# A change to a kernel

A Trainium2 kernel in Tile for eight cores. Each change is traced through the code before it is run; then its result is given, and at the end why.

## The inputs

From the reference program:

~~~python
kernel_name = 'mk_cond_seq_d1_seqx_r2_440f1b'
~~~

The reference program's inputs, by name, type and shape, before any split over the cores:

~~~text
x: bfloat16 [8, 512, 576]
cond_1152: bfloat16 [8, 576]
L0_cond_qkv_w: bfloat16 [576, 1728]
L0_cond_qkv_b: bfloat16 [1728]
L0_cond_out_w: bfloat16 [576, 576]
L0_cond_out_b: bfloat16 [576]
L0_cond_w1: bfloat16 [576, 2304]
L0_cond_b1: bfloat16 [2304]
L0_cond_w2: bfloat16 [2304, 576]
L0_cond_b2: bfloat16 [576]
L0_cond_ada_w: bfloat16 [576, 3456]
L0_cond_ada_b: bfloat16 [3456]
~~~

## The kernel

This version passes the check below.

~~~python
import contextlib
from concourse import bass, mybir
from concourse.masks import make_identity
from concourse.libnrt import PhysicalAddress
from concourse.replica_groups import get_dma_mask_from_physical, logical_to_physical_core_id
BF = mybir.dt.bfloat16
F32 = mybir.dt.float32
I32 = mybir.dt.int32
AX = mybir.AxisListType.X
ACT = mybir.ActivationFunctionType
ALU = mybir.AluOpType
B, T, D, H, HD, E = 8, 512, 576, 16, 36, 4
F = E * D
EPS = 1e-6
KC = [(112 * i, 112) for i in range(4)] + [(448, 128)]
NT = T // 128
NM = F // 128
LIMIT = 70.0 * 6.0
def input_shard_spec():
    ax = ("core_a", "core_b", "hbm")
    return {"x": (ax, None, None), "cond_1152": (ax, None)}
def kernel(tc, ins, outs):
    nc = tc.nc
    x, c = ins["x"], ins["cond_1152"]
    qkv_w, qkv_b = ins["L0_cond_qkv_w"], ins["L0_cond_qkv_b"]
    out_w, out_b = ins["L0_cond_out_w"], ins["L0_cond_out_b"]
    w1, b1 = ins["L0_cond_w1"], ins["L0_cond_b1"]
    w2, b2 = ins["L0_cond_w2"], ins["L0_cond_b2"]
    ada_w, ada_b = ins["L0_cond_ada_w"], ins["L0_cond_ada_b"]
    out = outs[0]
    def row_ap(src, offset, dims):
        a = src[:].copy()
        return bass.AP(tensor=a.tensor, offset=a.offset + offset, ap=[list(d) for d in dims])
    with (
        tc.sbuf_pool(name="w", bufs=1) as wp,
        tc.sbuf_pool(name="act", bufs=1) as ap_,
        tc.sbuf_pool(name="p", bufs=5) as pp,
        tc.sbuf_pool(name="tmp", bufs=2) as tp,
        tc.tile_pool(name="dram", bufs=1, space=bass.MemoryType.DRAM) as dp,
        contextlib.ExitStack() as banks,
    ):
        def psum(ns, np_):
            banks.close()
            return (
                banks.enter_context(tc.psum_pool(name="ps_s", bufs=ns, reuse_waits="tile")),
                banks.enter_context(tc.psum_pool(name="ps_p", bufs=np_, reuse_waits="tile")),
            )
        pss, psp = psum(2, 4)
        identf = wp.tile([128, 128], F32, name="identf")
        make_identity(nc, identf[:])
        nc.scalar.preload_act_table_set("natural_log_exp_and_others")
        zero = wp.tile([128, T], BF, name="zero")
        nc.vector.memset(zero[:], 0.0)
        vec1 = wp.tile([32, 128], BF, name="vec1")
        vec2 = wp.tile([64, 128], BF, name="vec2")
        nc.vector.memset(vec1[:], 0.0)
        nc.vector.memset(vec2[:], 0.0)
        xt = wp.tile([128, NT, D], BF, name="xt")
        ada01 = wp.tile([128, 5, 2 * D], BF, name="ada01", tag="ada01")
        ada25 = wp.tile([128, 5, 4 * D], BF, name="ada25", tag="big")
        wqkv = wp.tile([128, 5, 3 * D], BF, name="wqkv", tag="wqkv")
        wo = wp.tile([128, 5, D], BF, name="wo")
        w1s = wp.tile([128, 5, F], BF, name="w1s")
        w2s = wp.tile([128, NM, D], BF, name="w2s")
        b2r = wp.tile([128, D], BF, name="b2r")
        bg = wp.tile([128, 4, 144], BF, name="bg")
        def load_kc(dst, src, c0, c1, eng, d0=None):
            e0 = c0 if d0 is None else d0
            e1 = e0 + c1 - c0
            eng.dma_start(out=dst[:112, 0:4, e0:e1], in_=src[0:448, c0:c1].rearrange("(k p) c -> p k c", p=112))
            eng.dma_start(out=dst[:, 4, e0:e1], in_=src[448:576, c0:c1])
        xv = x[0].rearrange("(p t) d -> p t d", t=NT)
        nc.sync.dma_start(out=xt[:, 0:2, :], in_=xv[:, 0:2, :])
        nc.sync.dma_start(out=xt[:, 2:4, :], in_=xv[:, 2:4, :])
        nc.scalar.dma_start(out=vec1[10:15, :], in_=row_ap(c, 0, [(112, 5), (1, 128)]))
        nc.sync.dma_start(out=vec1[0:10, :], in_=row_ap(ada_b, 0, [(D, 2), (112, 5), (1, 128)]))
        load_kc(ada01, ada_w, 0, 2 * D, nc.sync)
        for n in range(2):
            nc.gpsimd.dma_start(
                out=vec2[33 + 4 * n : 37 + 4 * n, :].rearrange("j (g d) -> j g d", g=4),
                in_=row_ap(qkv_b, n * D, [(144, 4), (36, 4), (1, 32)]),
            )
        qb = wp.tile([33, 2 * D], BF, name="qb")
        nc.gpsimd.dma_start(out=qb[32:33, :], in_=row_ap(qkv_b, 0, [(2 * D, 1), (1, 2 * D)]))
        nc.gpsimd.dma_start(out=vec2[0:18, :], in_=row_ap(b1, 0, [(128, NM), (1, 128)]))
        nc.gpsimd.dma_start(out=vec2[18:23, :], in_=row_ap(qkv_b, 2 * D, [(112, 5), (1, 128)]))
        for c0, c1 in ((0, 288), (D, D + 288), (288, D), (D + 288, 2 * D), (2 * D, 3 * D)):
            load_kc(wqkv, qkv_w, c0, c1, nc.sync)
        load_kc(ada25, ada_w, 2 * D, 6 * D, nc.sync, 0)
        for g in range(4):
            nc.sync.dma_start(out=bg[32 * g : 32 * g + 32], in_=row_ap(ada_b, 2 * D + 144 * g, [(0, 32), (D, 4), (1, 144)]))
        load_kc(wo, out_w, 0, D, nc.sync)
        nc.sync.dma_start(out=wo[112:113, 0, :], in_=row_ap(out_b, 0, [(D, 1), (1, D)]))
        nc.sync.dma_start(out=b2r[:], in_=row_ap(b2, 0, [(0, 128), (1, D)]))
        w2v = w2[:, :].rearrange("(k p) c -> p k c", p=128)
        def load_w2(a, b):
            nc.sync.dma_start(out=w2s[:, a:b, :], in_=w2v[:, a:b, :])
        load_w2(0, NM)
        load_kc(w1s, w1, 0, F, nc.sync)
        ident = wp.tile([128, 128], BF, name="ident")
        gm = wp.tile([128, 4], F32, name="gm")
        jm = wp.tile([128, 4], F32, name="jm")
        sm = wp.tile([128, 4], F32, name="sm")
        qm = wp.tile([128, 1], F32, name="qm")
        perm = wp.tile([128, 128], BF, name="perm")
        ones = wp.tile([128, 1], F32, name="ones")
        nhalf = wp.tile([128, 1], F32, name="nhalf")
        epsb = wp.tile([128, 1], F32, name="epsb")
        vT1 = wp.tile([128, 32], F32, name="vT1")
        vT2 = wp.tile([128, 64], F32, name="vT2")
        yT = ap_.tile([128, 5, T], BF, name="yT", tag="yT")
        qT = ap_.tile([128, 5, T], BF, name="qT", tag="qT")
        kT = ap_.tile([128, 8, T], BF, name="kT", tag="kT")
        V = ap_.tile([128, NT, H, HD + 1], BF, name="V", tag="V")
        qam = wp.tile([128, 5], F32, name="qam")
        kam = wp.tile([128, 5], F32, name="kam")
        wx = wp.tile([128, 5, 128], BF, name="wx")
        xb = ap_.tile([128, NT, D], F32, name="xb")
        scb = wp.tile([128, 5, 32], BF, name="scb")
        b2m = wp.tile([128, D], F32, name="b2m")
        attn = ap_.tile([128, NT, H, HD], BF, name="attn")
        atn = attn[:].rearrange("p t h d -> p t (h d)")
        x2 = ap_.tile([128, NT, D], F32, name="x2")
        aT = ap_.tile([128, 5, T], BF, name="aT")
        y2T = ap_.tile([128, 5, T], BF, name="y2T", tag="yT")
        ET = mybir.EngineType
        order = lambda: tc.manual_schedule(engines={ET.PE, ET.Activation, ET.DVE, ET.Pool})
        def mods_rows(ms, dt, eng):
            ps = psp.tile([128, 2, 144], F32, name="mrow_ps", tag="p")
            for kk, (k0, kn) in enumerate(KC):
                for g in range(4):
                    mov = ada25[:kn, kk, :].rearrange("p (m c) -> p m c", m=4)[:, ms, 144 * g : 144 * g + 144]
                    nc.tensor.matmul(ps[32 * g : 32 * g + 32], scb[:kn, kk, :], mov, start=kk == 0, stop=kk == 4)
            r = wp.tile([128, 2, 144], dt, name=f"mrow{dt}")
            nc.vector.tensor_add(r[:], ps[:], bg[:, ms, :])
            d = dp.tile([2, 4, 144], dt, name=f"mrow_d{dt}")
            eng.dma_start(out=d[:].rearrange("n g c -> g n c"), in_=r[:].rearrange("(g r) n c -> g r n c", g=4)[:, 0])
            return d
        def ln_stats(src, name):
            st = tp.tile([128, 2, 6], F32, name=name + "_st")
            for hf in range(2):
                nc.vector.bn_stats(st[:, hf, :], src[:, hf * 288 : hf * 288 + 288])
            mv = tp.tile([128, 2], F32, name=name + "_mv")
            nc.vector.bn_aggr(mv[:], st[:])
            return mv
        def ln_norm(src, t, mv, rs, name):
            xn = ap_.tile([128, D], BF, name=f"{name}_xn{t}", tag=f"xn{t}")
            nc.vector.tensor_scalar(xn[:], src, mv[:, 0:1], rs[:], ALU.subtract, ALU.mult)
            return xn
        def affine(eng, dst, src, mul, add):
            if eng == 0:
                nc.vector.tensor_scalar(dst, src, mul, add, ALU.mult, ALU.add)
            else:
                nc.scalar.activation(dst, src, ACT.Identity, bias=add, scale=mul)
        with order():
            nc.gpsimd.memset(ones[:], 1.0)
            nc.gpsimd.memset(nhalf[:], -0.5)
            nc.gpsimd.memset(epsb[:], EPS)
            for n in range(2):
                nc.gpsimd.tensor_copy(
                    vec2[32:33, :].rearrange("p (g n j d) -> p n g j d", g=4, n=2, j=4)[:, n],
                    qb[32:33, n * D : n * D + D].rearrange("p (j g d) -> p g j d", j=4, g=4)[:, :, :, 32:36],
                )
            nc.vector.tensor_copy(ident[:], identf[:])
            nc.vector.reduce_sum(gm[:], identf[:].rearrange("p (g r) -> p g r", g=4), axis=AX)
            for j in range(4):
                nc.vector.reduce_sum(jm[:, j : j + 1], identf[:].rearrange("p (g r) -> p g r", g=4)[:, :, 4 * j : 4 * j + 4], axis=mybir.AxisListType.XY)
            nc.vector.reduce_sum(sm[:], identf[:].rearrange("p (g r) -> p r g", g=4)[:, 16:20, :], axis=AX)
            nc.vector.reduce_sum(qm[:], jm[:], axis=AX)
            mvs, rss, xns = [], [], []
            ypair = [[None, None], [None, None]]
            qps = pss.tile([128, 2, T], F32, name="qps", tag="s")
            kps = pss.tile([128, 2, T], F32, name="kps", tag="s")
            qps = [qps[:, j, :] for j in range(2)]
            kps = [kps[:, j, :] for j in range(2)]
            def warm(n):
                for _ in range(n):
                    nc.tensor.matmul(qps[0], zero[:, 0:128], zero[:], start=True, stop=True)
            def ln1_rs(t):
                lv = tp.tile([128, 1], F32, name=f"lv{t}")
                nc.scalar.activation(lv[:], mvs[t][:, 1:2], ACT.Ln, bias=epsb[:])
                rs = tp.tile([128, 1], F32, name=f"rs{t}")
                nc.scalar.activation(rs[:], lv[:], ACT.Exp, scale=-0.5)
                rss.append(rs)
            def ln1_T(t, xn):
                if t % 2 == 0:
                    ypair[t // 2] = [psp.tile([128, 4, 256], BF, name=f"yps{t}{j}", tag="p") for j in range(2)]
                for kk, (k0, kn) in enumerate(KC):
                    nc.tensor.transpose(ypair[t // 2][kk % 2][:kn, kk // 2, t % 2 * 128 : t % 2 * 128 + 128], xn[:, k0 : k0 + kn], ident[:])
            m01_ps = [kps[1][:, 0:10]] * 2
            m01 = wp.tile([128, 10], F32, name="m01")
            def m01_mm(a, b):
                for ci in range(a, b):
                    c0 = KC[ci][0]
                    for kk, (k0, kn) in enumerate(KC):
                        for n in range(2):
                            nc.tensor.matmul(
                                m01_ps[ci][:, 2 * ci + n : 2 * ci + n + 1], ada01[:kn, kk, n * D + c0 : n * D + c0 + 128], sc[:kn, kk : kk + 1],
                                start=ci in (0, 2) and kk == 0 and n == 0, stop=kk == 4, skip_group_check=True,
                            )
            def m01_add(a, b):
                cs = slice(2 * a, 2 * b)
                bias = vT1[:, 0:10].rearrange("p (n c) -> p c n", n=2)[:, a:b, :]
                nc.vector.tensor_add(m01[:, cs].rearrange("p (c n) -> p c n", n=2), m01_ps[a][:, cs].rearrange("p (c n) -> p c n", n=2), bias)
            def y_evac(half, kks):
                for kk in kks:
                    kn = KC[kk][1]
                    affine(kk % 2, yT[:kn, kk, half * 256 : half * 256 + 256], ypair[half][kk % 2][:kn, kk // 2, :], m01[:kn, 2 * kk + 1 : 2 * kk + 2], m01[:kn, 2 * kk : 2 * kk + 1])
            warm(6)
            v_ps = psp.tile([128, 32], BF, name="v_ps", tag="p")
            nc.tensor.transpose(v_ps[:], vec1[:], ident[:32, :32])
            warm(5)
            mvs.append(ln_stats(xt[:, 0, :], "ln10"))
            nc.vector.tensor_copy(vT1[:], v_ps[:])
            nc.vector.tensor_scalar_add(vT1[:, 5:10], vT1[:, 5:10], 1.0)
            cT = vT1[:, 10:15]
            sig = wp.tile([128, 5], F32, name="sig")
            nc.scalar.activation(sig[:], cT, ACT.Exp, scale=-1.0)
            ln1_rs(0)
            mvs.append(ln_stats(xt[:, 1, :], "ln11"))
            ln1_rs(1)
            nc.vector.tensor_scalar_add(sig[:], sig[:], 1.0)
            nc.vector.reciprocal(sig[:], sig[:])
            xns.append(ln_norm(xt[:, 0, :], 0, mvs[0], rss[0], "ln1"))
            ln1_T(0, xns[0])
            sc = wp.tile([128, 5], BF, name="sc")
            nc.vector.tensor_mul(sc[:], sig[:], cT)
            xns.append(ln_norm(xt[:, 1, :], 1, mvs[1], rss[1], "ln1"))
            ln1_T(1, xns[1])
            warm(1)
            mvs.append(ln_stats(xt[:, 2, :], "ln12"))
            ln1_rs(2)
            mvs.append(ln_stats(xt[:, 3, :], "ln13"))
            ln1_rs(3)
            m01_mm(0, 2)
            m01_add(0, 2)
            y_evac(0, (0, 1))
            m01_ps += [psp.tile([128, 10], F32, name="m01b_ps", tag="p")] * 3
            m01_mm(2, 5)
            m01_add(2, 5)
            y_evac(0, (2, 3, 4))
            xns.append(ln_norm(xt[:, 2, :], 2, mvs[2], rss[2], "ln1"))
            xns.append(ln_norm(xt[:, 3, :], 3, mvs[3], rss[3], "ln1"))
            def heads_mm(ps, col, kk, cols, a=0):
                kn = KC[kk][1]
                for g in range(4):
                    c0 = col + HD * g
                    nc.tensor.matmul(ps[32 * g : 32 * g + 32, cols], wqkv[:kn, kk, c0 : c0 + 32], yT[:kn, kk, a + cols.start : a + cols.stop], start=kk == 0, stop=kk == 4)
            def qk_half(half, cols, pss_):
                for kk in range(5):
                    for col, ps in zip(cols, pss_):
                        heads_mm(ps, col, kk, slice(half * 256, half * 256 + 256))
            qk_half(0, (0, 144), qps)
            ln1_T(2, xns[2])
            ln1_T(3, xns[3])
            y_evac(1, range(5))
            qk_half(0, (D, D + 144), kps)
            v2_ps = psp.tile([128, 64], BF, name="v2_ps", tag="p")
            nc.tensor.transpose(v2_ps[:], vec2[:], ident[:64, :64])
            nc.vector.tensor_copy(vT2[:], v2_ps[:])
            qk_half(1, (0, 144), qps)
            qk_half(1, (D, D + 144), kps)
            nc.gpsimd.memset(perm[:], 0.0)
            pv4 = perm[:].rearrange("p (g r) -> p g r", g=4)
            nc.gpsimd.tensor_copy(pv4[:, :, 0:16], identf[:].rearrange("p (g r) -> p g r", g=4)[:, :, 16:32])
            for n in range(2):
                for kk, (k0, kn) in enumerate(KC):
                    nc.gpsimd.tensor_copy(
                        wx[:kn, kk, :].rearrange("p (g n j d) -> p n g j d", g=4, n=2, j=4)[:, n],
                        wqkv[:kn, kk, n * D : n * D + D].rearrange("p (j g d) -> p g j d", j=4, g=4)[:, :, :, 32:36],
                    )
            nc.gpsimd.memset(V[:, :, :, HD : HD + 1], 1.0)
            nc.gpsimd.tensor_copy(scb[:], sc[:].unsqueeze(2).broadcast_to([128, 5, 32]))
            nc.gpsimd.memset(aT[96:128, 0, :], 1.0)
            def proj(lhs_of):
                ps = psp.tile([128, T], F32, name="proj", tag="p")
                for kk, (k0, kn) in enumerate(KC):
                    nc.tensor.matmul(ps[:], lhs_of(kk, kn), yT[:kn, kk, :], start=kk == 0, stop=kk == 4)
                return ps
            def absmax(dst, src):
                nc.vector.tensor_reduce(dst, src, AX, ALU.max, apply_absolute_value=True)
            def qk_tile(k, j, ps, eng, a=0, b=T):
                dst, bias = (kT if k else qT)[:, j, :], vT2[:, 33 + 4 * k + j : 34 + 4 * k + j]
                if eng:
                    nc.scalar.activation(dst[:, a:b], ps, ACT.Identity, bias=bias)
                else:
                    nc.vector.tensor_scalar_add(dst[:, a:b], ps, bias)
                if b == T:
                    absmax((kam if k else qam)[:, j : j + 1], dst)
            def qk_piece(k, j, a=0, b=T):
                ps = psp.tile([128, b - a], F32, name="hproj", tag="p")
                for kk in range(5):
                    heads_mm(ps, k * D + 144 * j, kk, slice(0, b - a), a)
                qk_tile(k, j, ps[:], 0, a, b)
            exm = wp.tile([128, 1], BF, name="exm")
            qk = wp.tile([128, 5], F32, name="qk")
            ex = wp.tile([128, T], BF, name="ex")
            kx = wp.tile([128, T], BF, name="kx")
            def extras():
                ps = proj(lambda kk, kn: wx[:kn, kk, :])
                nc.scalar.activation(ex[:], ps[:], ACT.Identity, bias=vT2[:, 32:33])
                absmax(exm[:], ex[:])
            def extras_k():
                ps = psp.tile([128, T], F32, name="kxps", tag="p")
                nc.tensor.matmul(ps[:], perm[:], ex[:], start=True, stop=True)
                nc.scalar.copy(kx[:], ps[:])
            def extras_max():
                ps = psp.tile([128, 1], F32, name="kxm", tag="p")
                nc.tensor.matmul(ps[:], perm[:], exm[:], start=True, stop=True)
                nc.vector.scalar_tensor_tensor(qk[:, 4:5], exm[:], qm[:], ps[:], ALU.mult, ALU.mult)
            def v_mm(t, h0, h1, a=0, b=5, ps=None):
                if ps is None:
                    ps = psp.tile([128, HD * (h1 - h0)], F32, name="vps", tag="p")
                for kk in range(a, b):
                    kn = KC[kk][1]
                    nc.tensor.matmul(ps[:], yT[:kn, kk, t * 128 : t * 128 + 128], wqkv[:kn, kk, 2 * D + HD * h0 : 2 * D + HD * h1], start=kk == 0, stop=kk == 4)
                return ps
            def v_evac(t, h0, h1, ps, eng=0):
                dst, src = V[:, t, h0:h1, 0:HD], ps[:].rearrange("p (h d) -> p h d", d=HD)
                if eng:
                    nc.scalar.copy(dst, src)
                else:
                    nc.vector.tensor_copy(dst, src)
            def v_tile(t, h0, h1, eng=0):
                v_evac(t, h0, h1, v_mm(t, h0, h1), eng)
            def kx_tile(j):
                nc.vector.tensor_scalar(kT[:, 4 + j, :], kx[:], jm[:, j : j + 1], sm[:, j : j + 1], ALU.mult, ALU.add)
            qk_tile(0, 0, qps[0], 1)
            qk_tile(0, 1, qps[1], 1)
            qk_tile(1, 0, kps[0], 1)
            qk_tile(1, 1, kps[1], 1)
            extras()
            v_tile(0, 0, 8, 1)
            extras_k()
            nc.vector.tensor_scalar_mul(qT[:, 4, :], ex[:], qm[:])
            ps = v_mm(1, 0, 8, 0, 3)
            extras_max()
            v_mm(1, 0, 8, 3, 5, ps)
            v_evac(1, 0, 8, ps, 1)
            def bound_in(j0, j1):
                n = j1 - j0
                qkx = wp.tile([128, n], F32, name=f"qkx{j0}")
                nc.vector.tensor_mul(qk[:, j0:j1], qam[:, j0:j1], kam[:, j0:j1])
                nc.vector.scalar_tensor_tensor(qkx[:], jm[:, j0:j1], qk[:, 4:5], qk[:, j0:j1], ALU.mult, ALU.add)
                qkm = wp.tile([128, 4, n], F32, name=f"qkm{j0}")
                nc.vector.tensor_mul(
                    qkm[:], qkx[:].unsqueeze(1).broadcast_to([128, 4, n]), gm[:].unsqueeze(2).broadcast_to([128, 4, n])
                )
                return qkm
            def bound_out(j0, j1, qkm):
                n = j1 - j0
                bound_ps = psp.tile([1, 4 * n], F32, name="bound_ps", tag="p")
                nc.tensor.matmul(bound_ps[:], ones[:], qkm[:].rearrange("p g j -> p (g j)"), start=True, stop=True)
                bound = wp.tile([1, 1], F32, name=f"bound{j0}")
                nc.vector.reduce_max(bound[:], bound_ps[:], axis=AX)
                safe = wp.tile([1, 1], I32, name=f"safe{j0}")
                nc.vector.tensor_scalar(safe[:], bound[:], LIMIT, None, ALU.is_le)
                return safe
            def load_safe(safe):
                return nc.values_load(
                    safe[:], engines=[ET.PE, ET.DVE], min_val=0, max_val=1,
                    skip_runtime_bounds_check_because="a comparison gives 0 or 1",
                )
            def guard(j0, j1, safe_r):
                with tc.If(safe_r < 1):
                    mx = tp.tile([128, 128], BF, name="mx")
                    nc.vector.memset(mx[:], 0.0)
                    for qt in range(NT):
                        sl = slice(qt * 128, qt * 128 + 128)
                        for j in range(j0, j1):
                            for g in range(4):
                                gs = slice(32 * g, 32 * g + 32)
                                ps = pss.tile([128, T], F32, name="srow", tag="s")
                                nc.tensor.matmul(ps[:], qT[gs, j, sl], kT[gs, j, :], start=True, stop=False)
                                nc.tensor.matmul(ps[:], qT[gs, 4, sl], kT[gs, 4 + j, :], start=False, stop=True)
                                col = 32 * g + 16 + j
                                nc.vector.tensor_reduce(mx[:, col : col + 1], ps[:], AX, ALU.max, negate=True)
                        mps = pss.tile([128, 128], BF, name="mps", tag="s")
                        nc.tensor.transpose(mps[:], mx[:], ident[:])
                        nc.vector.tensor_add(qT[:, 4, sl], qT[:, 4, sl], mps[:])
            qkm = bound_in(0, 2)
            kx_tile(0)
            v_tile(2, 0, 8, 1)
            safe = bound_out(0, 2, qkm)
            v_tile(3, 0, 8, 1)
            ps = v_mm(0, 8, 12)
            guard(0, 2, load_safe(safe))
            v_evac(0, 8, 12, ps)
        m2 = wp.tile([128, D], BF, name="m2")
        m5 = wp.tile([128, D], BF, name="m5")
        def scores(j, half, kp):
            P = pp.tile([128, 4, 2, 256], BF, name="P")
            ss = [pss.tile([128, 2, 2, 256], F32, name="s") for _ in range(2)]
            qs = slice(half * 256, half * 256 + 256)
            for kj, qj in ((j, j), (4 + j, 4)):
                for k2 in range(2):
                    ks = slice((2 * kp + k2) * 128, (2 * kp + k2) * 128 + 128)
                    for g in range(4):
                        gs = slice(32 * g, 32 * g + 32)
                        nc.tensor.matmul(
                            ss[g // 2][:, g % 2, k2, :], kT[gs, kj, ks], qT[gs, qj, qs],
                            start=qj == j and k2 == 0, stop=qj == 4, skip_group_check=True,
                        )
            for pr in range(2):
                nc.scalar.activation(P[:, 2 * pr : 2 * pr + 2], ss[pr][:], ACT.Exp, scale=1.0 / 6.0)
            return P
        def pv(u, half, Ps):
            o = psp.tile([128, 2, 2, HD + 1], F32, name="o", tag="p")
            for hh in range(2):
                for qt in range(2):
                    for kt in range(NT):
                        P = Ps[kt // 2]
                        nc.tensor.matmul(o[:, qt, hh, :], P[:, 2 * (u % 2) + hh, kt % 2, qt * 128 : qt * 128 + 128], V[:, kt, 2 * u + hh, :], start=kt == 0, stop=kt == 3)
            rz = tp.tile([128, 2, 2, 1], F32, name="rz")
            nc.vector.reciprocal(rz[:], o[:, :, :, HD : HD + 1])
            nc.vector.tensor_mul(attn[:, 2 * half : 2 * half + 2, 2 * u : 2 * u + 2, :], o[:, :, :, 0:HD], rz[:].broadcast_to([128, 2, 2, HD]))
        def attn_T(half, kks, eng=0, pool=None):
            ps = (pool or psp).tile([128, 4, 256], BF, name="aps", tag="s" if pool else "p")
            for n, kk in enumerate(kks):
                k0, kn = KC[kk]
                for j in range(2):
                    nc.tensor.transpose(ps[:kn, n, j * 128 : j * 128 + 128], atn[:, 2 * half + j, k0 : k0 + kn], ident[:])
            for n, kk in enumerate(kks):
                kn = KC[kk][1]
                dst, bias = aT[:kn, kk, half * 256 : half * 256 + 256], vT2[:kn, 18 + kk : 19 + kk]
                if eng:
                    nc.scalar.activation(dst, ps[:kn, n, :], ACT.Identity, bias=bias)
                else:
                    nc.vector.tensor_scalar_add(dst, ps[:kn, n, :], bias)
        halves = lambda v: v.rearrange("p (h c) -> p h c", h=2)
        def out_proj(t):
            ps = pss.tile([128, 2, T], F32, name="ops", tag="s")
            for hf in range(2):
                sl = slice(hf * 288, hf * 288 + 288)
                for kk, (k0, kn) in enumerate(KC):
                    rn = kn + 1 if kk == 0 else kn
                    nc.tensor.matmul(ps[:, hf, 0:288], aT[:rn, kk, t * 128 : t * 128 + 128], wo[:rn, kk, sl], start=kk == 0, stop=kk == 4)
            xn2[t] = ps
        def residual(t):
            nc.vector.tensor_add(halves(x2[:, t, :]), xn2[t][:, :, 0:288], halves(xt[:, t, :]))
        def ln2_st(t):
            xn2[t] = tp.tile([128, 2, 6], F32, name=f"ln2{t}_st")
            for hf in range(2):
                nc.vector.bn_stats(xn2[t][:, hf, :], x2[:, t, hf * 288 : hf * 288 + 288])
        xn2 = {}
        def ln2a(t):
            mv = tp.tile([128, 2], F32, name=f"ln2{t}_mv")
            nc.vector.bn_aggr(mv[:], xn2[t][:])
            rs = tp.tile([128, 1], F32, name=f"rs{t}")
            if t < 2:
                lv = tp.tile([128, 1], F32, name=f"lv{t}")
                nc.scalar.activation(lv[:], mv[:, 1:2], ACT.Ln, bias=epsb[:])
                nc.scalar.activation(rs[:], lv[:], ACT.Exp, scale=-0.5)
            else:
                nc.vector.tensor_scalar_add(rs[:], mv[:, 1:2], EPS)
                nc.gpsimd.tensor_tensor(rs[:], rs[:], nhalf[:], ALU.pow)
            xn2[t] = (mv, rs)
        def ln2b(t):
            mv, rs = xn2[t]
            xn2[t] = ln_norm(x2[:, t, :], t, mv, rs, "ln2")
        def res2(t):
            nc.gpsimd.tensor_add(xb[:, t, :], x2[:, t, :], b2m[:])
        def y2_T(half):
            pool, tag = (pss, "s") if half else (psp, "p")
            pa, pb = (pool.tile([128, 3, 256], BF, name=f"yps2{i}", tag=tag) for i in range(2))
            for j in range(2):
                for kk, (k0, kn) in enumerate(KC):
                    nc.tensor.transpose((pa, pb)[kk % 2][:kn, kk // 2, j * 128 : j * 128 + 128], xn2[2 * half + j][:, k0 : k0 + kn], ident[:])
            for kk, (k0, kn) in enumerate(KC):
                affine(kk % 2, y2T[:kn, kk, half * 256 : half * 256 + 256], (pa, pb)[kk % 2][:kn, kk // 2, :], m34[:kn, 5 + kk : 6 + kk], m34[:kn, kk : kk + 1])
        def w1_tile(half, j):
            mts = range(4 * j, min(4 * j + 4, NM))
            cs = slice(half * 256, half * 256 + 256)
            ps = pss.tile([128, 4, 256], F32, name="hps", tag="s")
            for mt in mts:
                for kk, (k0, kn) in enumerate(KC):
                    nc.tensor.matmul(ps[:, mt % 4, :], w1s[:kn, kk, mt * 128 : mt * 128 + 128], y2T[:kn, kk, cs], start=kk == 0, stop=kk == 4)
            for mt in mts:
                nc.scalar.activation(hT[:, mt, cs], ps[:, mt % 4, :], ACT.Gelu_apprx_tanh, bias=vT2[:, mt : mt + 1])
        COLS = [[(0, 288), (288, 288)]] * 3 + [[(0, 288), (288, 288)]]
        def w2_tile(t, c0, cn):
            sl = slice(c0, c0 + cn)
            ps = psp.tile([128, cn], F32, name="fps", tag="p")
            for mt in range(NM):
                nc.tensor.matmul(ps[:], hT[:, mt, t * 128 : t * 128 + 128], w2s[:, mt, sl], start=mt == 0, stop=mt == NM - 1)
            nc.vector.tensor_add(fin[:, t, sl], ps[:], xb[:, t, sl])
        def scale_wo(kk):
            rn = KC[kk][1] + (1 if kk == 0 else 0)
            nc.vector.tensor_mul(wo[:rn, kk, :], wo[:rn, kk, :], m2[:rn, :])
        def scale_w2(a, b, eng=nc.vector):
            for mt in range(a, b):
                eng.tensor_mul(w2s[:, mt, :], w2s[:, mt, :], m5[:])
        def keep_warm(n):
            ps = psp.tile([128, T], F32, name="idle", tag="p")
            for _ in range(n):
                nc.tensor.matmul(ps[:], zero[:, 0:128], zero[:], start=True, stop=True)
        def fill(step):
            nonlocal safe
            if step < 2:
                qk_piece(step, 2)
            elif step < 6:
                qk_piece(step // 2 - 1, 3, step % 2 * 256, step % 2 * 256 + 256)
            elif step == 7:
                safe = load_safe(safe)
                ps = v_mm(2, 8, 12)
                guard(2, 4, safe)
                v_evac(2, 8, 12, ps)
            elif step < 9:
                v_tile(step - 5, 8, 12)
            elif step == 10:
                d = mods_rows(slice(0, 4, 3), BF, nc.sync)
                for n, r in ((0, m2), (1, m5)):
                    nc.sync.dma_start(out=r[:], in_=d[n : n + 1].rearrange("o g c -> o (g c)").broadcast_to([128, D]))
            elif step < 14:
                v_tile((9, 11, 12, 13).index(step), 12, 16)
                if step in (11, 12):
                    attn_T(step - 11, (0, 1))
            elif step == 14:
                d = mods_rows(slice(1, 3), F32, nc.sync)
                nc.sync.dma_start(out=m34r[:], in_=row_ap(d, 0, [(D, 2), (112, 5), (1, 128)]))
            else:
                attn_T(0, (2,))
                keep_warm(1)
        def post(step):
            nonlocal qkm, safe
            if step < 3:
                kx_tile(step + 1)
            if step == 5:
                qkm = bound_in(2, 4)
            if step == 6:
                safe = bound_out(2, 4, qkm)
            if step >= 12:
                scale_wo(step - 12)
                scale_w2(step - 12, step - 11, nc.gpsimd)
            if step == 15:
                scale_wo(4)
                scale_w2(4, 12, nc.gpsimd)
                nc.gpsimd.tensor_mul(b2m[:], m5[:], b2r[:])
        m34r = wp.tile([10, 128], F32, name="m34r")
        m34 = wp.tile([128, 10], F32, name="m34")
        pss, psp = psum(3, 2)
        with order():
            prev = Ps = None
            for step in range(16):
                j, half, kp = step // 4, step // 2 % 2, step % 2
                if kp == 0:
                    prev, Ps = Ps, []
                Ps.append(scores(j, half, kp))
                fill(step)
                if prev is not None:
                    pj, ph = (j, 0) if half else (j - 1, 1)
                    pv(2 * pj + kp, ph, prev)
                post(step)
        hT = wp.tile([128, NM, T], BF, name="hT", tag="big")
        fin = ap_.tile([128, NT, D], BF, name="fin", tag="V")
        rA = wp.tile([128, 2, 7, D], BF, name="rA", tag="wqkv")
        rB = ap_.tile([128, 7, D], BF, name="rB", tag="kT")
        rC = wp.tile([128, 7, D], BF, name="rC", tag="ada01")
        recv = [rA[:, 0], rA[:, 1], rB, rC]
        with order():
            pv(6, 1, Ps)
            attn_T(0, (3, 4), 0, pss)
            pv(7, 1, Ps)
            out_proj(0)
            attn_T(1, (2, 3, 4), 1)
            residual(0)
            ln2_st(0)
            ln2a(0)
            out_proj(1)
            residual(1)
            ln2_st(1)
            ln2a(1)
            out_proj(2)
            ps = psp.tile([128, 10], F32, name="m34_ps", tag="p")
            nc.tensor.transpose(ps[:], m34r[:], identf[:10, :10])
            nc.vector.tensor_copy(m34[:, 0:5], ps[:, 0:5])
            nc.vector.tensor_scalar_add(m34[:, 5:10], ps[:, 5:10], 1.0)
            ln2b(0)
            out_proj(3)
            ln2b(1)
            y2_T(0)
            for t in range(2, 4):
                residual(t)
                ln2_st(t)
                ln2a(t)
            res2(0)
            res2(1)
            scale_w2(12, 14, nc.gpsimd)
            res2(2)
            res2(3)
            w1_tile(0, 0)
            ln2b(2)
            ln2b(3)
            w1_tile(0, 1)
            scale_w2(14, 18)
            w1_tile(0, 2)
            w1_tile(0, 3)
            w1_tile(0, 4)
            w2_tile(0, 0, 288)
            y2_T(1)
            w2_tile(0, 288, 288)
            for t in range(1, 4):
                if t == 2:
                    for j in range(5):
                        w1_tile(1, j)
                for c0, cn in COLS[t]:
                    w2_tile(t, c0, cn)
        ov = out.rearrange("b (p t) d -> b p t d", t=NT)
        pieces = [(0, 0, D), (1, 0, D)] + [(t, c0, cn) for t in (2, 3) for c0, cn in COLS[t]]
        with tc.collective(replica_groups=[list(range(8))], shared_outs=[rA[:], rB[:], rC[:]], sems=len(pieces)) as cc:
            for arm in tc.SwitchCoreId([ET.Pool, ET.SP], n=128):
                r = arm.logical % 8
                tgt = PhysicalAddress.from_phys(logical_to_physical_core_id(arm.logical - r), arm.pa.node_id)
                mask_ = get_dma_mask_from_physical(arm.pa.phys, tgt.phys)
                if r == 0:
                    cc.wait_entry_barrier(synchronizes=[])
                    n = 0
                    for s in range(1, 8):
                        sp = logical_to_physical_core_id(arm.logical + s)
                        n += bin(get_dma_mask_from_physical(sp, arm.pa.phys)).count("1")
                for i, (t, c0, cn) in enumerate(pieces):
                    cs = slice(c0, c0 + cn)
                    if r:
                        cc.remote_dma(recv[t][:, r - 1, cs], fin[:, t, cs], remote_sem=cc.sems[i], pid=tgt.pnc, routing_id=tgt.rid, dma_engine_mask=mask_)
                    else:
                        cc.wait_inc(cc.sems[i], n, acquire=[recv[t][:, :, cs]])
                        nc.sync.dma_start(out=ov[0, :, t, cs], in_=fin[:, t, cs])
                        nc.sync.dma_start(out=ov[1:8, :, t, cs].rearrange("b p d -> p b d"), in_=recv[t][:, :, cs])
~~~

## The check

Each version is built for the chip and then run in the instruction-level simulator with its race detector on. The run must end, and the outputs must be finite and agree with the reference within bounds. A version can fail by a data race, a semaphore race, a deadlock, NaN or inf, wrong values, a read of memory that it has not written, or a refusal by the build. The simulator fills memory that was never written with NaN and refuses most reads of bytes that still belong to an earlier tile. Tile gives a tile its slot at its first write; tiles of one tag take their slots in the order in which the code first writes them, while other ready work may be reordered; a deadlock over slots is found when the kernel is built.

## Change 1, to the kernel above

~~~diff
--- before.py
+++ after.py
@@ -370,12 +370,12 @@
                         for j in range(j0, j1):
                             for g in range(4):
                                 gs = slice(32 * g, 32 * g + 32)
-                                ps = pss.tile([128, T], F32, name="srow", tag="s")
+                                ps = psp.tile([128, T], F32, name="srow", tag="p")
                                 nc.tensor.matmul(ps[:], qT[gs, j, sl], kT[gs, j, :], start=True, stop=False)
                                 nc.tensor.matmul(ps[:], qT[gs, 4, sl], kT[gs, 4 + j, :], start=False, stop=True)
                                 col = 32 * g + 16 + j
                                 nc.vector.tensor_reduce(mx[:, col : col + 1], ps[:], AX, ALU.max, negate=True)
-                        mps = pss.tile([128, 128], BF, name="mps", tag="s")
+                        mps = psp.tile([128, 128], BF, name="mps", tag="p")
                         nc.tensor.transpose(mps[:], mx[:], ident[:])
                         nc.vector.tensor_add(qT[:, 4, sl], qT[:, 4, sl], mps[:])
             qkm = bound_in(0, 2)
~~~

### Trace

1. Hunk, first line: in `guard`, `srow` ([128, 512] F32) moves from `pss` tag "s" to `psp` tag "p". Second line: `mps` ([128, 128] BF) moves the same way. Touched: PSUM slots of "p" and "s", and everything that holds a "p" slot around the two `guard` calls. Shapes, operands, indices and DMA semaphores stay.

2. Space. The first phase has `psum(2, 4)`: "s" is [128, 2, 512] F32, 4096 B, two banks each, so 4 banks, and "p" has 4 slots of one bank, 8 in all. The second has `psum(3, 2)`: 6 + 2 = 8 banks. `srow` is 512 × 4 = 2048 B, exactly one bank; `mps` is 256 B, padded to one bank. Tag "p" already has 2048 B tiles (`proj`, `idle`), so no slot grows. Each matmul output stays in one bank.

3. Which pool does `guard` see? `psp` is a variable of `kernel`, reassigned by `pss, psp = psum(3, 2)`, and read when `guard` runs. The first call gets the 4-slot pool, the step-7 call the 2-slot pool. Both are open at that moment.

4. First call: `ps = v_mm(0, 8, 12)`, then `guard(0, 2, ...)`, then `v_evac(0, 8, 12, ps)`. The `vps` tile lives across the whole guard and holds one "p" slot. Earlier "p" tiles (`kxps`, `kxm`, the `vps` of tiles 2 and 3, `bound_ps`) have had their last reader written before. Three slots remain. The guard takes one per (qt, j, g): 4 × 2 × 4 = 32 `srow` and 4 `mps`, each last read by the DVE instruction that follows it.

5. Second call, the tight one. At step 7, `scores(1, 1, 1)` writes two "s" tiles, both read by Exp. Then `ps = v_mm(2, 8, 12)` takes one of two "p" slots. Who holds the other? Step 6 ended with `pv(2, 0, prev)`, whose `o` is last read by `tensor_mul`, then `bound_out(2, 4, qkm)`, whose `bound_ps` is last read by `reduce_max`. Both readers precede in code order and neither waits for anything of step 7, so one slot is free.

6. Loop by hand in that slot: qt=0, j=2, g=0 writes `srow`, and `tensor_reduce` frees it; g=1 takes the same slot after that reduce. Middle trip qt=1, j=3, g=2: likewise. Last: qt=3, j=3, g=3, reduce, then `mps`, read by `tensor_add`. No iteration needs two "p" tiles live at once: `mps` is first written after the last `srow` reduction. One slot suffices.

7. Would a strictly rotating choice land on the held `vps`? The second `srow` would then wait on `v_evac`, which is behind the guard: a deadlock. Slots are handed out from a free pool, so a held slot is not a candidate, and the released one is. That closes it, though it is the point on which the forecast leans.

8. PSUM conflict: do row tiles collide? `gs` changes with g, and matmuls of different row tiles of one tiling mode may not write one bank and quadrant together. With one slot, g=1's matmul waits for g=0's DVE reduce, which waits for both of g=0's matmuls, so they are apart. With three slots they are in different banks. The two matmuls of one `srow` share a row tile. Nor does `start=True` harm `vps`: the Trainium skill's PSUM page limits the clearing to the bank written, and `vps` is in another.

9. The If. `load_safe` loads the register on PE and DVE; the body has only PE and DVE instructions, as `memset`, `matmul`, `tensor_reduce`, `transpose`, `tensor_add` show. First-phase slots were last read by ACT in part (`v_tile(3, 0, 8, 1)`), so PE waits on ACT; that ACT copy is earlier and needs nothing of the body. If the branch is skipped, `vps` is still complete and `v_evac` reads it. Later "p" tiles (`o` at step 7) reuse a slot touched in the body; Tile generates those waits, and every body tile has its last reader inside the body.

10. Values: `mx`, `qT[:, 4, sl]` and the order of reads and writes are unchanged. `mps` stays BF, the type of `mx`, as the transpose needs. No byte of `srow` or `mps` is read before written.

11. Weighing: no certain fault found. The riskiest new access is `srow` at step 7 in the 2-slot pool with `vps` held; it is closed by `tensor_reduce(mx[:, col : col + 1], ps[:], ...)` freeing the other slot each trip, given free-pool allocation. A slot deadlock is the residual risk. The forecast is a pass, with less overlap inside the guard of step 7.

Verdict before the run: it passes the check (chance of passing: 79 in 100).

### Result

The version deadlocked.

~~~text
concourse.bass_interp.DeadlockException: Deadlock detected!
Tile rA_1836 (needed by I-2424, InstRemoteDMABroadcastHostgenTriggerAnt from kernel.py::610) is waiting for a slot of tag 'wqkv' of pool 'w' (bufs=1); all of that tag's slots are held by wqkv_129.
Tile rB_1837 (needed by I-2424, InstRemoteDMABroadcastHostgenTriggerAnt from kernel.py::610) is waiting for a slot of tag 'kT' of pool 'act' (bufs=1); all of that tag's slots are held by kT_183.
Tile srow_624 (needed by I-621, BassTileConditionalBlock from kernel.py::365) is waiting for a slot of tag 'p' of pool 'ps_p' (bufs=4); only 1 of that tag's slots is held (by vps_611), but this control-flow block can't start until as many are free as its body uses.
If the tiles on a line above must be live at the same time, raise bufs= for their tag or give some of them another tag.
Core 0, ins I-764, InstTensorCopy from kernel.py::323 deadlocked waiting for instruction I-621, BassTileConditionalBlock from kernel.py::365 to start in instruction I-764
Core 0, ins I-770, BassTilePoolBoundary (release boundary of pool ps_p) from kernel.py::43 deadlocked waiting for instruction I-746, InstMatmult from kernel.py::374 to complete in instruction I-770
Core 0, ins I-770, BassTilePoolBoundary (release boundary of pool ps_p) from kernel.py::43 deadlocked waiting for instruction I-658, InstTensorTensor from kernel.py::380 to complete in instruction I-770
Core 0, ins I-770, BassTilePoolBoundary (release boundary of pool ps_p) from kernel.py::43 deadlocked waiting for instruction I-721, InstTensorReduce from kernel.py::377 to complete in instruction I-770
Core 0, ins I-770, BassTilePoolBoundary (release boundary of pool ps_p) from kernel.py::43 deadlocked waiting for instruction I-633, InstMatmult from kernel.py::374 to complete in instruction I-770
[cut]
~~~

## Trying a fix

The `srow_624` line says that conditional block I-621 cannot start until as many "p" slots are free as its body uses. Of bufs=4 only one is held, by `vps_611`. Recounted, the first `guard` writes 4 × 2 × 4 = 32 `srow` and 4 `mps`, so its body evidently takes all four. `ps = v_mm(0, 8, 12)` fills `vps` before it, and `v_evac(0, 8, 12, ps)` comes after it; the copy I-764 waits for I-621 to start. That closes the circle. The move to `psp` set it off; the `rA` and `rB` lines likely follow from it. The block needs every "p" slot free at its start. Evacuating before `guard` supplies that and keeps `v_mm` where it was. Step 7 has the same order with two slots, so it is mended too.

~~~diff
--- before.py
+++ after.py
@@ -385,6 +385,6 @@
             v_tile(3, 0, 8, 1)
             ps = v_mm(0, 8, 12)
+            v_evac(0, 8, 12, ps)
             guard(0, 2, load_safe(safe))
-            v_evac(0, 8, 12, ps)
         m2 = wp.tile([128, D], BF, name="m2")
         m5 = wp.tile([128, D], BF, name="m5")
@@ -504,6 +504,6 @@
                 safe = load_safe(safe)
                 ps = v_mm(2, 8, 12)
+                v_evac(2, 8, 12, ps)
                 guard(2, 4, safe)
-                v_evac(2, 8, 12, ps)
             elif step < 9:
                 v_tile(step - 5, 8, 12)
~~~

Each `vps` now has its last reader before the block, and that DVE copy needs only its own matmuls. Every earlier "p" tile is also read before, `bound_ps`, `o`, and the `vps` of tiles 2 and 3 among them. So 4 of 4 and 2 of 2 slots can be free. `V` and `qT` are separate tiles, so values stay, and the pools still take 8 banks. The residual risk is a later fault hidden by the first deadlock. Chance of passing: 90 in 100.

The patched version passed the check.

The run confirms that evacuating `vps` before `guard` removes the deadlock; the patched version was not run on a chip. It cures the fault for the check and keeps both moves to `psp`. It gives up placing the `v_evac` copy behind the guard: the block now also waits for that copy. The step 7 swap was not run alone, so the need for it is not proven. No other printed place calls `guard`.

## Why change 1 failed

The deciding rule comes from the message: a control-flow block starts only when as many slots of a tag are free as its body uses. A tile that is live across the block, with its last reader behind it, is therefore taken out of what the body can have. The body's number is not printed, but it follows: one of four slots is held and the three free ones are not enough, so the body, with its 36 tiles, uses all four.

Before the change the body used tag "s" of `pss`. The "s" tiles written before each guard have their last readers in front of it: `qk_tile` for the first, the Exp of `scores` for the second.

On a chip. The build stops while the instructions are being ordered, so no program exists and nothing reaches a chip.

The trace in hindsight. Step 6 went wrong with "One slot suffices", and step 11 repeated it when it called the risk closed by each reduction "freeing the other slot each trip". Both treated the tiles as allocated one at a time inside the block. That holds for straight-line code; for a `tc.If`, which is scheduled as one discrete unit, the slots are needed before it starts.

Step 7 asked nearly the right question and even named the wait on `v_evac`, "which is behind the guard: a deadlock". It dismissed it with the free pool, without asking how many slots the block must have at its start. Step 4 had already counted what the block could get, "Three slots remain".

Step 5 calls the second call the tight one. The message names the first guard, with four slots. The second has the same shape and would likely stop too; that was not run. The patched version swaps the order there as well.

To carry over. When tiles allocated inside a `tc.If` body move to another tag, check which tiles of that tag are live across the block and released only behind it. Count all the slots that the body uses, which are at most the `bufs` of the tag however many tiles it writes, as needed free before it starts, not one slot reused per iteration.
